# A change to a kernel

A Trainium2 kernel in raw Bass. Each change is traced through the code before it is run; then its result is given, and at the end why.

## The inputs

The reference program's inputs, by name, type and shape:

~~~text
L0_attn_x: float32 [2, 4096, 256]
L0_attn_f_in_proj: float32 [1024, 256]
L0_attn_f_conv_w: float32 [512, 1, 4]
L0_attn_f_conv_b: float32 [512]
L0_attn_f_x_proj: float32 [96, 512]
L0_attn_f_dt_w: float32 [512, 64]
L0_attn_f_dt_b: float32 [512]
L0_attn_f_A_log: float32 [512, 16]
L0_attn_f_D: float32 [512]
L0_attn_f_out_proj: float32 [256, 512]
L0_attn_b_in_proj: float32 [1024, 256]
L0_attn_b_conv_w: float32 [512, 1, 4]
L0_attn_b_conv_b: float32 [512]
L0_attn_b_x_proj: float32 [96, 512]
L0_attn_b_dt_w: float32 [512, 64]
L0_attn_b_dt_b: float32 [512]
L0_attn_b_A_log: float32 [512, 16]
L0_attn_b_D: float32 [512]
L0_attn_b_out_proj: float32 [256, 512]
L0_attn_ln_g: float32 [256]
L0_attn_ln_b: float32 [256]
L0_ffn_w1_w: float32 [1024, 256]
L0_ffn_w1_s: float32 [1024]
L0_ffn_w2_w: float32 [1024, 256]
L0_ffn_w2_s: float32 [1024]
L0_ffn_h1_w: float32 [1024, 1024]
L0_ffn_h1_s: float32 [1024]
L0_ffn_h2_w: float32 [1024, 1024]
L0_ffn_h2_s: float32 [1024]
L0_ffn_w3_w: float32 [256, 1024]
L0_ffn_w3_s: float32 [256]
L0_c: float32 [2, 256]
L0_wmod: float32 [256, 1536]
~~~

## The kernel

This version passes the check below. Parts that the changes do not touch are left out, as marked.

~~~python
from contextlib import ExitStack
import concourse.bass as bass
from concourse import mybir
F32 = mybir.dt.float32
F32R = mybir.dt.float32r
BF16 = mybir.dt.bfloat16
I32 = mybir.dt.int32
ALU = mybir.AluOpType
ACT = mybir.ActivationFunctionType
P = 128
BATCH, SEQ, DM = 2, 4096, 256
DI, DS, DCONV, DTR, DH = 512, 16, 4, 64, 1024
LNK = 7
T = 512
# ... lines 15 to 18 left out
TS = T // P
KM = DM // P
KI = DI // P
KH = DH // P
HALO = DCONV - 1
B0 = DTR
# ... lines 25 to 28 left out
NU = 2 * DS
J_LN, J_X, J_CONV, J_B, J_DT, J_Z = (0, 1), (2, 3, 4, 5), (6, 7, 8, 9), 10, (11, 12, 13, 14), (15, 16, 17, 18)
# ... lines 31 to 35 left out
AT_B, AT_C = 28, 36
NFB = 2
BANK = (0, 1, 0, 1, 0, 1, 0, 1, 0, 1, 1, 1, 1, 0, 1, 0, 1, 0, 1, 1, 0, 1, 0, 0, 0, 0, 0, 0)
START = {J_B: AT_B, J_C: AT_C, **{j: g for jobs, gs in AT.items() for j, g in zip(jobs, gs)}}
FIRST_Z = (56, 58, 51, 37)
FIRST_START = {**START, **dict(zip(J_Z, FIRST_Z))}
# ... lines 42 to 45 left out
FRONT = tuple(j for j in START if j not in TAIL and j not in MID)
NDA = 3
NH, NDBX = 8, 4
# ... lines 49 to 51 left out
A_UNITS = tuple(A_FIRST + A_STEP * i for i in range(NA))
B_UNITS = tuple(k for k in range(NU) if k not in A_UNITS)
NBU, NDG, DIAG = len(B_UNITS), 2, T + 1
D_UNITS = tuple(k for k in range(NU) if k not in P_UNITS)
ND, NP = len(D_UNITS), len(P_UNITS)
ACT_LAG, DVE_LAG = 3, 2
# ... lines 58 to 60 left out
AT_EXP = (51, 56)
AT_LNP = (51, 58)
NORM_STAT, NORM_AGGR, RSTD_S = 4, 5, 8
AT_XD = (13, 16, 18, 21)
ADD_S = (29, 0)
U_S = (30, 10)
BP = 4
NB = NU // BP
SINIT = 2
# ... lines 70 to 80 stand in the diff
    def __init__(self, ps, c, d):
        self.ps, self.c, self.d = ps, c, d
        self.batch = d % BATCH
        self.step = c + d // BATCH if isinstance(c, int) else c + (d // BATCH)
    def go(self, k):
        if isinstance(self.c, int):
            n = self.number() + k
            return Chunk(n // NCH, n % NCH // BATCH, n % BATCH)
        return Chunk(self.ps, self.c, self.d + k)
    def number(self):
        return NCH * self.ps + BATCH * self.c + self.d if isinstance(self.c, int) else None
    def first(self):
        return self.number() == 0
# ... lines 94 to 104 left out
def wait(eng, sem, value):
    if not (isinstance(value, int) and value <= 0):
        eng.wait_ge(sem, value)
def adaln_mamba_ffn(nc, a, out, yb_dram, yf_dram, xn_dram, b_dram, w_raw):
# ... lines 109 to 113 left out
    with ExitStack() as ctx:
        def sem(name):
            return ctx.enter_context(nc.semaphore(name))
        def sbuf(c, name, shape, dt=F32):
            return c.enter_context(nc.sbuf_tensor(name, shape, dt))
        bank = [ctx.enter_context(nc.psum_tensor(f"bank{i}", [P, T], F32)) for i in range(8)]
# ... lines 120 to 124 left out
        fcol = sbuf(ctx, "fcol", [P, 4, KH])
        any_odd = sbuf(ctx, "any_odd", [1, 1], I32)
# ... lines 127 to 129 left out
        with ExitStack() as early:
            passes = {n: sbuf(early, n, shape) for n, shape in (
                ("w_in", [P, KM, 2 * DI]), ("diag", [P, KI * DCONV, P]), ("dt0", [P, KI, T]), ("u0", [P, KI, T]),
                ("xx", [P, BATCH, TS, DM]), ("hT", [P, KM, T]), ("xpre", [P, KI, T + HALO]))}
# ... lines 134 to 142 left out
        sbuf(ctx, "rest", [P, KI, HALO])
        S = {n: sem(n) for n in SEM_NAMES}
        J = Join(S, x1, base, jx, jy, xn2, gain, norm_c, stat2, mvj, mv2)
        d_dram = nc.dram_tensor("d_dram", (BATCH, NA, P * DIAG), F32, kind="Internal").ap()
        c_dram = nc.dram_tensor("c_dram", (BATCH, DS, T), F32, kind="Internal").ap()
        mamba(nc, a, bank, ident, cols, mod, gain, norm_c, fcol, any_odd, passes, w1, w2, J, x_v, yb_v, yf_v, xn_v, b_dram,
              c_dram, d_dram, w_raw, S)
# ... lines 150 to 156 stand in the diff
    "c_fill", "d_zero", "d_init", "d_st", "d_in0", "d_in1", "a_fill", "weigh_d", "weigh_p", "turned", "skip", "y_turned", "y_evac",
    "y_out", "xn_in", "xn_out",
]
class Join:
    FJN, FLN = 10, 5
    def __init__(self, S, x1, base, jx, jy, xn, gain, norm_c, stat, mvj, mv):
        self.S, self.x1, self.base, self.jx, self.jy, self.xn = S, x1, base, jx, jy, xn
# ... lines 164 to 172 left out
    def make_base(self, dve, ch, step):
        S, q, base = self.S, ch.batch, self.base
# ... lines 175 to 177 left out
        if step == 1:
            dve.wait_ge(S["join"], ch.at(self.FJN, 1))
            dve.wait_ge(S["jx_in"], ch.at(16, 16))
            dve.tensor_tensor(base[:, :, :], base[:, :, :], self.jx[:, :, :], ALU.add).then_inc(S["join"], 1)
        if step == 2:
            dve.wait_ge(S["join"], ch.at(self.FJN, 2))
            dve.tensor_tensor(base[:, :, :], base[:, :, :], self.gains(2, q, TS), ALU.add).then_inc(S["join"], 1)
    def join(self, dve, ch, step):
        S, q, x1, mvj, stat = self.S, ch.batch, self.x1, self.mvj, self.stat
        if step == 0:
            dve.wait_ge(S["yf_in"], ch.at(16, 16))
            dve.sem_inc(S["go"], 1)
            dve.wait_ge(S["yb_in"], ch.at(16, 16))
            dve.sem_inc(S["go"], 1)
            dve.wait_ge(S["join"], ch.at(self.FJN, 3))
            dve.tensor_tensor(x1[:, q, :, :], x1[:, q, :, :], self.jy[:, :, :], ALU.add).then_inc(S["join"], 1)
        if step == 1:
# ... lines 195 to 199 left out
            dve.sem_inc(S["go"], 1)
# ... lines 201 to 204 left out
            dve.tensor_scalar(mvj[:, :, 2], mvj[:, :, 1], 1 / 16, EPS, ALU.mult, ALU.add).then_inc(S["join"], 1)
# ... lines 206 to 217 left out
    def norm(self, dve, ch, step, xn_free):
        S, q, x1, mv, stat = self.S, ch.batch, self.x1, self.mv, self.stat
        if step == 0:
            dve.wait_ge(S["join"], ch.at(self.FJN, self.FJN))
            dve.sem_inc(S["go"], 1)
            wait(dve, S["ln2"], ch.at(self.FLN, -1))
# ... lines 224 to 227 left out
            dve.sem_inc(S["go"], 1)
# ... lines 229 to 238 left out
    def powers(self, pool, ch):
        S, mvj, mv, norm_c = self.S, self.mvj, self.mv, self.norm_c
# ... lines 241 to 243 left out
        pool.tensor_tensor(mv[:, :, 3], mv[:, :, 1], norm_c[:, 0, :], ALU.add).then_inc(S["ln2"], 1)
# ... lines 245 to 248 left out
class Gains:
    BRANCH, FFN = 13, 8
    def __init__(self, pool, S, done):
        self.pool, self.S, self.n = pool, S, done
    def step(self, ins):
        self.n += 1
        ins.then_inc(self.S["gain_p"], 1)
        self.pool.wait_ge(self.S["gain_p"], self.n)
# ... lines 257 to 279 left out
def mamba(nc, a, bank, ident, cols, mod, gain, norm_c, fcol, any_odd, passes, w1, w2, J, x_v, yb_v, yf_v, xn_v, b_dram,
          c_dram, d_dram, w_raw, S):
    FB, DA, CB, YB = bank[0:2], bank[2:5], bank[5], bank[6:8]
    fill, drain = [S[f"fill{i}"] for i in range(NFB)], [S[f"drain{i}"] for i in range(NFB)]
    b_in, c_in, d_in = (S["b_in0"], S["b_in1"]), (S["c_in0"], S["c_in1"]), (S["d_in0"], S["d_in1"])
    PASS = ("b_", "f_")
    HW = 2 * P
    with ExitStack() as c:
# ... lines 288 to 299 left out
        xD = sb("xD", [P, KI, T])
# ... lines 301 to 307 left out
        uT = sb("uT", [P, TS, HW])
        dg = sb("dg", [P, NDG, TS, P])
        one_r = c.enter_context(nc.sbuf_tensor("m_one_r", [P, 1], BF16))
        odd_sum = sb("odd_sum", [1, 1])
        dbB = sb("dbB", [P, T])
        Ct = sb("Ct", [P, BATCH, TS, 2 * DS])
        Bs = sb("Bs", [P, 2, BP, T])
        Cs = sb("Cs", [P, 2, T])
        dBx = sb("dBx", [P, NDBX, 2, T])
        h = sb("h", [P, NH, 2, T])
        state = sb("state", [P, BATCH, NU, 2])
        acc = sb("acc", [P, TS, HW])
        ysb = sb("ysb", [P, TS, DM])
# ... lines 321 to 354 left out
        def wait_drained(eng, ch, i):
            b, k = job(ch, i)
            eng.wait_ge(drain[b], k + 1)
        def wait_free(eng, ch, i):
            b, k = job(ch, i)
            wait(eng, drain[b], k)
# ... lines 361 to 371 left out
        def weighed(k):
            return sum(j < k for j in (P_UNITS if k in P_UNITS else D_UNITS))
        def made(k):
            return sum(j < k for j in B_UNITS) if k >= 0 else sum(j < k + NU for j in B_UNITS) - NBU
        def dbx_ring(ch, k):
            return ch.at(NBU, made(k))
        pieces = []
        for name in FFN_WEIGHTS:
            rows_p = PIECE // a[name].shape[1] * P
# ... lines 381 to 396 stand in the diff
            if k == 1:
                return dt0[:, j, :]
# ... lines 399 to 404 left out
        def _(sp):
# ... lines 406 to 408 left out
            def load_out(ps):
                sp.dma_start(w_out[:, :, :], a[PASS[ps] + "out_projT"].rearrange("(k p) n -> p k n", p=P)
                             ).then_inc(S["w_out"], 16)
            def load_x(ch):
                if rev(ch):
                    wait(sp, S["ln"], ch.at(LNK, 0))
                    sp.dma_start(xy[:, :, :], x_v[ch.batch, ch.time(True)]).then_inc(S["x_in"], 16)
# ... lines 416 to 418 left out
                    sp.sem_inc(S["go"], 1)
                    sp.wait_ge(S["xn_out"], 16 * NCH)
                sp.sem_inc(S["go"], 1)
                sp.dma_start(xn[:, :, :], xn_v[ch.batch, ch.time(False)]).then_inc(S["xn_in"], 16)
            def store_xn(ch):
                sp.wait_ge(S["ln"], ch.at(LNK, 7))
                sp.dma_start(xn_v[ch.batch, ch.time(True)], xn[:, :, :]).then_inc(S["xn_out"], 16)
            def store_b(ch):
                wait_drained(sp, ch, J_B)
                sp.dma_start(b_dram[ch.batch], dbB[B0:B0 + DS, :]).then_inc(S["b_st"], 16)
                sp.dma_start(c_dram[ch.batch], dbB[B0 + DS:B0 + 2 * DS, :]).then_inc(S["b_st"], 16)
            def store_diagonals(ch):
                wait_drained(sp, ch, J_B)
                if ch.first():
                    sp.sem_inc(S["go"], 1)
                    sp.wait_ge(S["d_init"], 16 * BATCH * NA)
                s = B0 + A_FIRST - DS
                by_diagonal = d_dram[ch.batch].rearrange("i (p w) -> i p w", w=DIAG)
                for n in range(TS):
                    sp.dma_start(by_diagonal[:, :, n * P], dbB[s:s + A_STEP * (NA - 1) + 1:A_STEP, n * P:(n + 1) * P],
                                 allow_slow_non_contiguous=True).then_inc(S["d_st"], 16)
            def load_b(ch, j):
                wait(sp, S["dbx"], ch.at(NBU, made(BP * (j - 1))))
                if j == 0:
                    sp.sem_inc(S["go"], 1)
                    sp.wait_ge(S["b_st"], ch.at(32, 32))
                s = BP * j % DS
                sp.dma_start(Bs[:, j % 2, :, :], b_dram[ch.batch, s:s + BP, :].partition_broadcast(P)
                             ).then_inc(b_in[j % 2], 16)
            def load_c(ch, n):
                i = ch.at(NP, n)
                wait(sp, S["weigh_p"], i - 1)
                if n == 0:
                    sp.sem_inc(S["go"], 1)
                    sp.wait_ge(S["b_st"], ch.at(32, 32))
                sp.dma_start(Cs[:, i % 2, :], c_dram[ch.batch, P_UNITS[n] % DS, :].partition_broadcast(P)
                             ).then_inc(c_in[i % 2], 16)
            def load_d(ch, i):
                n = ch.at(NA, i)
                wait(sp, S["a_fill"], 2 * (n - NDG + 1))
                if i == 0:
                    sp.sem_inc(S["go"], 1)
                    sp.wait_ge(S["d_st"], ch.at(64, 64))
                sp.dma_start(dg[:, n % NDG, :, :], d_dram[ch.batch, i, 0:P * T].rearrange("(p t c) -> p t c", t=TS, c=P)
                             ).then_inc(d_in[n % NDG], 16)
            def store_y(ch):
                wait_drained(sp, ch, J_OUT[0])
                sp.sem_inc(S["go"], 1)
                wait_drained(sp, ch, J_OUT[1])
                y_v = yb_v if rev(ch) else yf_v
                sp.dma_start(y_v[ch.batch, ch.time(rev(ch))], ysb[:, :, :]).then_inc(S["y_out"], 16)
            def prologue(ch):
# ... lines 471 to 473 left out
                load_x(ch)
                for k in range(KM):
# ... lines 476 to 507 stand in the diff
                wait_filled(sp, ch, J_Z[-1])
                sp.sem_inc(S["go"], 1)
                sp.wait_ge(S["dbx"], ch.at(NBU, 0))
                sp.sem_inc(S["go"], 1)
# ... lines 512 to 515 left out
                for i, name in enumerate(("ln_g", "ln_b", "w3_s")):
                    sp.dma_start(lng[:, i, :], a[name].partition_broadcast(P)).then_inc(S["lng_in"], 16)
# ... lines 518 to 520 left out
                sp.wait_ge(S["w_raw"], 16 * sum(w.shape[0] // RAW_ROWS for w in w_raw.values()))
# ... lines 522 to 524 left out
            def body(ch):
                if ch.last():
                    wait_filled(sp, ch, J_Z[-1])
                    load_front(1)
                if ch.ps == 1 and ch.number() == NCH + 1:
                    wait_filled(sp, ch.go(-2), J_OUT[1])
# ... lines 531 to 538 stand in the diff
                    load_ffn(ch)
                load_b(ch, 2)
# ... lines 541 to 548 stand in the diff
                if norms(ch, 2):
                    store_xn(ch.go(2))
                load_c(ch, 7)
                load_b(ch, 6)
                if has(ch, 1):
                    store_b(ch.go(1))
                load_d(ch, 2)
                load_c(ch, 8)
                load_c(ch, 9)
                load_d(ch, 3)
                load_b(ch, 7)
# ... lines 560 to 563 left out
                load_d(ch, 4)
                if has(ch, 1):
                    store_diagonals(ch.go(1))
                    load_b(ch.go(1), 0)
                    load_b(ch.go(1), 1)
# ... lines 569 to 572 left out
        def _(pe):
# ... lines 574 to 584 left out
            def front(ch, g):
                q = ch.batch
# ... lines 587 to 594 left out
                for m in range(KI):
# ... lines 596 to 613 left out
                    if g == AT_DT[m]:
                        if m == 0:
                            wait_drained(pe, ch, J_B)
# ... lines 617 to 623 left out
                if g == AT_C:
                    rows = B0 + 2 * DS
                    wait_drained(pe, ch, J_B)
# ... lines 627 to 643 left out
            def fill_a(ch, g):
                for i, k in enumerate(A_UNITS):
# ... lines 646 to 653 left out
                    pe.wait_ge(S["scan"], tile - NDA + 1)
# ... lines 655 to 677 left out
            def spread_c(ch, k):
# ... lines 679 to 683 left out
                wait(pe, S["weigh_d"], ch.at(ND, n))
                s = DS + k % DS
                for t in range(TS):
                    mm = pe.matmul(CB[:, t * P:(t + 1) * P], Ct[:, ch.batch, t, s:s + 1].broadcast_to((P, P)), ident[:, :],
                                   start=True, stop=True, is_transpose=True)
                mm.then_inc(S["c_fill"], 1)
            def turn_h(ch, k, b):
                s = k % DS
                if b == 0:
                    if s == 0:
                        wait(pe, S["y_evac"], ch.at(4, 2 * (k // DS)))
# ... lines 695 to 698 left out
                for t in range(2):
                    for m in range(2):
                        o = t * HW + m * P
                        tok = (2 * b + t) * P
                        mm = pe.matmul(YB[b][:, o:o + P], h[:, k % NH, m, tok:tok + P], ident[:, :],
# ... lines 704 to 707 left out
            def turn_skip(ch, half):
                pe.wait_ge(S["skip"], ch.at(KI, 2 * half + 2))
                for t in range(TS):
                    for m in range(2):
                        o = t % 2 * HW + m * P
                        mm = pe.matmul(YB[t // 2][:, o:o + P], xD[:, 2 * half + m, t * P:(t + 1) * P], ident[:, :],
                                       start=False, stop=True, is_transpose=True, skip_group_check=True)
                mm.then_inc(S["y_turned"], 1)
            def body(ch):
                for k in range(NU):
                    spread = unit(ch, k - W_LAG)
# ... lines 719 to 724 stand in the diff
                            turn_h(*done, b)
                            if b == 1 and done[1] % DS == DS - 1:
                                turn_skip(done[0], done[1] // DS)
# ... lines 728 to 737 left out
            def sum_odd(n):
                for i in (2 * n, 2 * n + 1):
                    pe.wait_ge(S["p_ne"], i + 1)
                    for o in (0, T):
                        mm = pe.matmul(YB[1][0:1, :], one_r[:, :], flags(i)[:, o:o + T], start=(i == 0 and o == 0),
                                       stop=(i == 2 * NPIECE - 1 and o == T))
                    mm.then_inc(S["p_sum"], 1)
            def prologue(ch):
                pe.wait_ge(S["const"], 5)
                pe.sem_inc(S["go"], 1)
                pe.wait_ge(S["silu_c"], 1)
                pe.sem_inc(S["go"], 1)
                pe.wait_ge(S["wm_in"], 32)
                for j in range(4):
                    for k in range(KM):
                        mm = pe.matmul(YB[0][:, 2 * j:2 * j + 2], wm_first(k)[:, j * P:(j + 1) * P], cs[:, k, :],
                                       start=(k == 0), stop=(k == KM - 1))
# ... lines 755 to 762 stand in the diff
                    k = g - at
                    if not 0 <= k < KM:
# ... lines 765 to 769 left out
                            pe.sem_inc(S["go"], 1)
# ... lines 771 to 796 left out
        def _(act):
            def front(ch, g):
                q = ch.batch
                cv = cols[:, ch.ps, :]
# ... lines 801 to 813 stand in the diff
                for k in range(KM):
                    if g == AT_LN[k]:
                        if ch.first() and k == 0:
                            act.wait_ge(S["mod"], 2)
                            act.sem_inc(S["go"], 1)
# ... lines 819 to 822 left out
                for m in range(KI):
                    if g == AT_X[m] + KM - 1:
                        if m == 0:
                            wait(act, S["halo"], ch.at(2, -2))
# ... lines 827 to 831 left out
                        if m == KI - 1:
                            for i in (KI - 2, KI - 1):
# ... lines 834 to 837 left out
                    if g == AT_CONV[m] + DCONV - 1:
                        wait_filled(act, ch, J_CONV[m])
                        b = BANK[J_CONV[m]]
# ... lines 841 to 846 stand in the diff
                if g == AT_B + KI - 1:
                    wait(act, S["b_st"], ch.at(32, 0))
                    if not ch.first():
                        act.sem_inc(S["go"], 1)
                        act.wait_ge(S["d_st"], ch.at(64, 0))
                    rows = B0 + 2 * DS
                    wait_filled(act, ch, J_B)
                    act.copy(dbB[0:rows, :], FB[BANK[J_B]][0:rows, :]).then_inc(drain[BANK[J_B]], 1)
                if g == AT_C:
                    rows = B0 + 2 * DS
                    wait(act, S["c_fill"], ch.at(ND, -ND))
                    wait_filled(act, ch, J_C)
                    turned = FB[BANK[J_C]][:, 0:TS * rows].rearrange("p (t s) -> p t s", s=rows)
                    act.copy(Ct[:, q, :, :], turned[:, :, B0:]).then_inc(drain[BANK[J_C]], 1)
                for m in range(KI):
# ... lines 862 to 867 left out
            def xi_silu(ch, g):
                for half in range(2):
                    if g == AT_XI[half]:
                        if half == 0:
                            wait(act, S["u_ready"], ch.at(2, 0))
# ... lines 873 to 875 left out
                        act.activation(xi[:, m:m + 2, :], u[ch.batch][:, m:m + 2, :], ACT.Silu).then_inc(S["xi"], 1)
            def scale_skip(ch, g):
                for m in range(KI):
                    if g == AT_XD[m]:
                        if m == 0:
                            act.wait_ge(S["xi"], ch.at(2, 2))
                            act.sem_inc(S["go"], 1)
                            wait(act, S["y_turned"], ch.at(2, 0))
                        col = COL_D + m
                        act.activation(xD[:, m, :], xi[:, m, :], ACT.Copy, scale=cols[:, ch.ps, col:col + 1]
# ... lines 886 to 903 left out
                    act.sem_inc(S["go"], 1)
                    wait_filled(act, before[0], J_Y[before[1] + 1])
                    act.sem_inc(S["go"], 1)
# ... lines 907 to 910 left out
            def tail(ch, g):
                for i in range(2):
                    if g == AT_OUT[i] + 3 + ACT_LAG:
                        if i == 0:
                            wait(act, S["y_out"], ch.at(16, 0))
# ... lines 916 to 919 left out
            def norm_x(ch):
                wait(act, S["xn_out"], ch.at(16, 0))
                if not ch.first():
                    act.sem_inc(S["go"], 1)
                    wait_filled(act, ch.go(-1), J_LN[1])
                    act.sem_inc(S["go"], 1)
# ... lines 926 to 929 left out
            def decay(ch, k):
                j, m = divmod(k, 2)
                half, s = divmod(j, DS)
                if s == 0 and m == 0:
                    if ch.first() and half == 0:
                        act.wait_ge(S["a_cols"], 3)
                        act.sem_inc(S["go"], 1)
                    act.wait_ge(S["dt_done"], ch.at(2, half + 1))
                if j in A_UNITS:
                    if m == 0:
                        act.wait_ge(S["turned"], ch.at(NU, j - NH + 1))
                    out = h[:, j % NH, m, :]
                else:
                    wait(act, S["scan"], ch.at(STEPS, k - NDA + 1))
                    out = DA[ch.at(STEPS, k) % NDA][:, :]
                m += 2 * half
                col = COL_A + m * DS + s
                act.activation(out, dt[ch.batch][:, m, :], ACT.Exp, scale=cols[:, ch.ps, col:col + 1]
                               ).then_inc(S["da"], 1)
            def keep_uT(ch, k):
                for m in range(2):
                    if k == AT_UT[m] + ACT_LAG:
                        wait_filled(act, ch, J_UT[m])
                        wait(act, S["a_fill"], ch.at(2 * NA, 0))
                        b = BANK[J_UT[m]]
                        act.copy(uT[:, :, m * P:(m + 1) * P], FB[b][:, :].rearrange("p (t n) -> p t n", n=P)
                                 ).then_inc(drain[b], 1)
            def rows(g):
                for e, at in enumerate(AT_ROWS):
                    if g != at + KM - 1 + ACT_LAG:
# ... lines 960 to 972 left out
                    ins.then_inc(drain[R_BANK], 1)
            copies = [(w_raw[name][r:r + RAW_ROWS], a[name][r:r + RAW_ROWS]) for name in w_raw
# ... lines 975 to 981 stand in the diff
                        evacuate(ch.go(-1), 1)
                    keep_uT(ch, k)
# ... lines 984 to 996 left out
                        if old:
                            keep_state(old[0], old[1] // 2)
# ... lines 999 to 1008 stand in the diff
                act.activation(cs[:, :, :], ct[:, :, :], ACT.Silu).then_inc(S["silu_c"], 1)
                norm_x(ch)
                act.wait_ge(S["cols_in"], 32)
# ... lines 1012 to 1019 stand in the diff
                        for d in range(2):
                            act.activation(cols[:, d, COL_A:], cols[:, d, COL_A:], ACT.Exp).then_inc(S["a_cols"], 1)
                        act.wait_ge(S["a_cols"], 2)
                        act.activation(cols[:, :, COL_A:], cols[:, :, COL_A:], ACT.Copy, scale=-1.0).then_inc(S["a_cols"], 1)
            def flush(ch):
                keep_state(ch, DS - 1)
# ... lines 1026 to 1030 left out
        def _(pool):
            def norm(ch):
                pool.wait_ge(S["ln"], ch.at(LNK, 2))
                pool.tensor_tensor(mv[:, :, 2], mv[:, :, 1], norm_c[:, 0, :], ALU.add).then_inc(S["ln"], 1)
# ... lines 1035 to 1040 left out
            def add_dt(ch, half):
                q = ch.batch
# ... lines 1043 to 1045 left out
                    pool.sem_inc(S["go"], 1)
                pool.wait_ge(S["sp_ln"], ch.at(2, half + 1))
                pool.tensor_tensor(dt[q][:, m, :], dt[q][:, m, :], u[q][:, m, :], ALU.add).then_inc(S["dt_done"], 1)
            def make_u(ch, half):
                q = ch.batch
# ... lines 1051 to 1053 left out
            def weigh_b(ch, k):
                if k not in B_UNITS:
                    return
                half, s = divmod(k, DS)
                m = slice(2 * half, 2 * half + 2)
                if k == next(i for i in B_UNITS if i // BP == k // BP):
                    j = k // BP
# ... lines 1061 to 1069 stand in the diff
                pool.tensor_tensor(dBx[:, dbx_ring(ch, k) % NDBX, :, :], u[ch.batch][:, m, :],
                                   Bs[:, k // BP % 2, k % BP, :].unsqueeze(1).broadcast_to((P, 2, T)),
                                   ALU.mult).then_inc(S["dbx"], 1)
            def weigh_c(ch, k):
# ... lines 1074 to 1077 left out
                pool.wait_ge(S["save"], ch.at(DS, k // 2 + 1))
# ... lines 1079 to 1081 left out
            def make_diag(k):
                if k == 0:
                    wait_drained(pool, Chunk(0, NC - 1, 1), J_CONV[-1])
                    pool.sem_inc(S["go"], 1)
                for i in range(DCONV * k, DCONV * k + DCONV):
                    ins = pool.tensor_scalar(diag[:, i, :], ident[:, :], cols[:, 1, COL_CW + i:COL_CW + i + 1], None, ALU.mult)
                if i == KI * DCONV - 1:
                    ins.then_inc(S["init"], 1)
            def body(ch):
                for k in range(NU):
                    weigh_b(ch, k)
                    old = unit(ch, k - W_LAG)
                    if old:
# ... lines 1095 to 1101 stand in the diff
                    if k == ADD_S[0] and has(ch, 1):
                        add_dt(ch.go(1), 0)
                    if norms(ch, 2) and k == RSTD_S:
# ... lines 1105 to 1107 left out
            def prologue(ch):
# ... lines 1109 to 1114 left out
                pool.affine_select(out=ident[:, :], in_=ident[:, :], compare_op=ALU.not_equal, fill=1.0, base=0,
# ... lines 1116 to 1120 left out
            def flush(ch):
                for k in range(NU - W_LAG, NU):
                    weigh_c(ch, k)
                pool.wait_ge(S["skip"], ch.at(KI, KI))
                pool.sem_inc(S["go"], 1)
                pool.wait_ge(S["lng_in"], 64)
                pool.sem_inc(S["go"], 1)
# ... lines 1128 to 1134 left out
        def _(dve):
            def norm(ch, slot):
                if slot == NORM_STAT:
                    dve.wait_ge(S["x_in"], ch.at(16, 16))
                    wait(dve, S["ln"], ch.at(LNK, 0))
# ... lines 1140 to 1144 left out
                    dve.sem_inc(S["go"], 1)
# ... lines 1146 to 1148 left out
            def gate(ch, g, m):
                q = ch.batch
# ... lines 1151 to 1155 left out
            def scan(ch, k, m):
                q = ch.batch
                i = 2 * k + m
                if m == 0:
                    wait(dve, S["turned"], ch.at(NU, k - NH + 1))
                    if k in B_UNITS:
# ... lines 1162 to 1168 stand in the diff
                o, da = h[:, k % NH, m, flip(ch)], DA[ch.at(STEPS, i) % NDA][:, flip(ch)]
                if k in A_UNITS:
                    dve.wait_ge(S["a_fill"], ch.at(2 * NA, 2 * A_UNITS.index(k) + m + 1))
                    decays, share = o, da
                else:
                    decays, share = da, dBx[:, dbx_ring(ch, k) % NDBX, m, flip(ch)]
                dve.tensor_tensor_scan(o, decays, share, initial, ALU.mult, ALU.add).then_inc(S["scan"], 1)
            def weigh_c(ch, k):
                if k not in D_UNITS:
                    return
                dve.wait_ge(S["save"], ch.at(DS, k // 2 + 1))
# ... lines 1180 to 1182 left out
            def body(ch):
                for k in range(NU):
                    for m in range(2):
                        g = 2 * k + m
                        scan(ch, k, m)
                        if has(ch, -1):
                            for i in (2, 3):
# ... lines 1190 to 1205 stand in the diff
                dve.memset(one_r[:, :], 1.0).then_inc(S["odd"], 1)
                for s in range(NU):
                    norm(ch, s)
                dve.wait_ge(S["cols_in"], 32)
                for k in range(KI * DCONV):
                    ins = dve.tensor_scalar(diag[:, k, :], ident[:, :], cols[:, 0, COL_CW + k:COL_CW + k + 1], None, ALU.mult)
                ins.then_inc(S["init"], 1)
                dve.wait_ge(S["mod_mm"], 1)
# ... lines 1214 to 1220 stand in the diff
                            for b in range(BATCH):
                                last = dve.tensor_scalar(cbc[:, k, b, :], ident[:, :], 0.0, cs[:, k, b:b + 1], ALU.mult, ALU.add)
                        last.then_inc(S["bcast_c"], 1)
# ... lines 1224 to 1235 stand in the diff
                x1_first = Chunk(0, 0, 0)
                J.join(dve, x1_first, 0)
                J.join(dve, x1_first, 1)
# ... lines 1239 to 1246 left out
def ffn(nc, a, sem, sbuf, bank, ident, mod, gain, fcol, any_odd, w1, w2, hT, ot, J, w_raw, SM, x_v, xn_v, yb_v, yf_v, out_v):
# ... lines 1248 to 1254 left out
    with ExitStack() as c:
# ... lines 1256 to 1265 left out
        S = {n: c.enter_context(nc.semaphore("f_" + n)) for n in
             ("go", "fin", "o_out", "hi", "lo",
              *(f"w_in{i}" for i in range(len(weights))),
              *(f"fill{i}" for i in range(NBK)), *(f"drain{i}" for i in range(NBK)))}
# ... lines 1270 to 1273 left out
        def job(ch, i):
            if F_LN <= i < F_LN + KM:
                i = i - F_LN - KM if ch.first() else i - FJOBS
# ... lines 1277 to 1288 left out
        def wait_drained(eng, ch, i):
            b, k = job(ch, i)
            eng.wait_ge(drain[b], k + 1)
        def wait_free(eng, ch, i):
            b, k = job(ch, i)
            wait(eng, drain[b], k)
# ... lines 1295 to 1298 left out
        def _(sp):
            def load_base(ch):
                wait(sp, S["join"], ch.at(FJN, 0))
                J.load_base(sp, (ch.batch, ch.time(False)), xn_v, x_v)
            def load_y(ch):
                if ch.number() >= BATCH:
                    sp.wait_ge(S["fin"], ch.go(-BATCH).at(2, 2))
                    sp.sem_inc(S["go"], 1)
                wait(sp, S["join"], ch.at(FJN, 4 - FJN))
                J.load_y(sp, (ch.batch, ch.time(False)), yf_v, yb_v)
            def body(ch):
# ... lines 1310 to 1314 left out
                sp.sem_inc(S["go"], 1)
                sp.dma_start(out_v[ch.batch, ch.time(False)], ot[:, :, :]).then_inc(S["o_out"], 16)
            load_base(Chunk(0, 0, 1))
            for i, name in enumerate(("ln_g", "ln_b", "w3_s")):
                sp.dma_start(ot[:, i, :], a[name].partition_broadcast(P)).then_inc(SM["lng_in"], 16)
# ... lines 1320 to 1326 left out
        def _(pe):
# ... lines 1328 to 1355 left out
                        pe.sem_inc(S["go"], 1)
                        pe.wait_ge(SM["w2_in"], 16)
                        pe.sem_inc(S["go"], 1)
# ... lines 1359 to 1384 left out
            odd = pe.value_load(any_odd[:, :])
# ... lines 1386 to 1390 left out
        def _(act):
            def evacuate(ch, i, j, dst, func, **args):
# ... lines 1393 to 1395 left out
                wait(act, S["lo"], tile(ch, j) + 1 - XR)
# ... lines 1397 to 1402 left out
            def body(ch):
# ... lines 1404 to 1406 left out
                for m in range(KH):
# ... lines 1408 to 1414 left out
                    act.activation(s1[:, m % 2, :], bank[b][:, :], ACT.Silu, scale=fcol[:, 0, m:m + 1]).then_inc(drain[b], 1)
# ... lines 1416 to 1427 left out
        def _(pool):
            pool.wait_ge(SM["lng_in"], 64 + 48)
            for k in range(KM):
                pool.sem_inc(S["go"], 1)
# ... lines 1432 to 1440 left out
        def _(dve):
# ... lines 1442 to 1453 left out
            def body(ch):
                q = ch.batch
                for m in range(KH + 1):
                    if m < KH:
# ... lines 1458 to 1461 left out
                        wait(dve, S["lo"], tile(ch, X_12 + m) + 1 - XR)
# ... lines 1463 to 1467 left out
                for m in range(KH):
                    rest(ch, X_H1 + m, F_H1 + m, gb[:, :, m, :])
                    if ch.first() and m == 0:
                        dve.wait_ge(SM["gain_p"], 2 * Gains.BRANCH)
                        for step in range(3):
                            J.make_base(dve, ch.go(1), step)
                    elif not ch.last():
                        first = 1 if ch.first() else 0
# ... lines 1476 to 1483 left out
                if ch.first():
                    dve.wait_ge(SM["gain_p"], 2 * (Gains.BRANCH + Gains.FFN))
                    dve.sem_inc(S["go"], 1)
                for i in range(2):
# ... lines 1488 to 1490 left out
                    wait(dve, S["o_out"], ch.at(16, 0))
# ... lines 1492 to 1494 left out
                    dve.tensor_tensor(o, o, x1[:, q, 2 * i:2 * i + 2, :], ALU.add).then_inc(S["fin"], 1)
# ... lines 1496 to 1529 left out
    b = nc.dram_tensor("b_dram", (BATCH, DS, T), F32, kind="Internal").ap()
# ... lines 1531 to 1535 left out
~~~

## The check

Each version is built for the chip and then run in the instruction-level simulator with its race detector on. The run must end, and the outputs must be finite and agree with the reference within bounds. A version can fail by a data race, a semaphore race, a deadlock, NaN or inf, wrong values, a read of memory that it has not written, or a refusal by the build. The simulator fills memory that was never written with NaN and refuses most reads of bytes that still belong to an earlier tile. The race detector takes semaphore waits and drains, with what follows from them, as order. Queue order serves between TensorE's matmuls and transposes, except in the row-tile case below; on another engine it does not order a compute instruction's write after an earlier compute instruction's read, whatever the distance. It also counts as data races, when nothing orders them, two engines on one PSUM bank and 32-partition quadrant, reads included; two matmuls from different row tiles of one tiling mode into one bank and quadrant; and two Pool instructions in which different Q7 cores both read or both write the same 16 partitions, the cores being counted from each operand's start partition. A wait on an engine's compute instruction covers its earlier compute instructions. Most reads of SBUF or PSUM bytes last written under another tensor's name are refused, padding included.

## Change 1, to the kernel above

~~~diff
--- before.py
+++ after.py
@@ -70,11 +70,15 @@
 FFN_WEIGHTS = ("w1T", "w2T", "h1T", "h2T", "w3T")
 PIECE, HALF = 2 * DH, DH
 NPIECE = sum(k * n for k, n in ((DM, DH), (DM, DH), (DH, DH), (DH, DH), (DH, DM))) // (P * PIECE)
-PBUF = (0, 1, 2, 3, 4, 5, 0, 1, 2, 3, 0)
-P_HELD = tuple(max((k for k in range(n) if PBUF[k] == PBUF[n]), default=None) for n in range(NPIECE))
-CAST_AT = (4, 7, 9, 13, 17, 22, 30, 35, 38, 40, 43)
-SUM_AT = (10, 10, 18, 18, 27, 28, 33, 36, 41, 43, 48)
-XN1_AT, A_AT = 28, 50
+P_Z, P_B, P_H, P_DT, P_U, P_XD = (0, 1), (2, 3), (4, 5, 6, 7), 8, 9, 10
+NROUND = 3
+CAST_AT = {0: 6, 1: 15, 2: 16, 3: 20, 4: 27, 5: 32, 9: 53, 10: 59}
+SUM_AT = (35, 35, 35, 35, 39, 41, 45, 50, 60)
+LATE_ODD, ODD_UNIT = {1: 9, 2: 10}, 4
+LATE_SUM = {2: 9, 3: 10}
+XN1_AT, A_AT, B_LOAD_AT, DECAY_AT = 53, 40, 39, 46
+FIRST_EXP, FIRST_LNP = (39, 56), (39, 58)
+FIRST_ADD = 2
 SA, CA, GA, SB_, CB_, GB = range(6)
 RAW_ROWS = 128
 class Chunk:
@@ -150,7 +154,7 @@
         ffn(nc, a, sem, sbuf, bank, ident, mod, gain, fcol, any_odd, w1, w2, hT2, ot, J, w_raw, S, x_v, xn_v, yb_v, yf_v, out_v)
 SEM_NAMES = [
     "w_raw", "ct_in", "cols_in", "wm_in", "lng_in", "wm2_in", "const", "silu_c", "bcast_c", "mod_mm", "mod", "a_cols",
-    *(f"p_in{i}" for i in range(6)), "p_cast", "p_ne", "p_sum", "odd", "gain_p",
+    *(f"p_in{i}" for i in range(11)), "p_cast", "p_ne", "p_sum", "odd", "gain_p",
     "w1_in", "w2_in", "yf_in", "yb_in", "jn_in", "jx_in", "join", "ln2",
     "w_in", "w_out", "init", "go", "x_in", "ln", "fill0", "fill1", "drain0", "drain1", "halo", "xi", "z",
     "sp_exp", "sp_ln", "dt_done", "u_ready", "b_st", "b_in0", "b_in1", "c_in0", "c_in1", "da", "dbx", "scan", "save",
@@ -381,16 +385,20 @@
             for r in range(0, a[name].shape[0], rows_p):
                 pieces.append(a[name][r:r + rows_p].rearrange("(p k) n -> p (k n)", p=P))
         def piece(n):
-            b = PBUF[n]
-            if b < 4:
-                return h[:, 2 * b:2 * b + 2, :, :].rearrange("p a b t -> p (a b t)")
-            return Bs[:, b - 4, :, :].rearrange("p s t -> p (s t)")
+            if n in P_H:
+                b = 2 * P_H.index(n)
+                return h[:, b:b + 2, :, :].rearrange("p a b t -> p (a b t)")
+            if n in P_B:
+                return Bs[:, P_B.index(n), :, :].rearrange("p s t -> p (s t)")
+            if n in P_Z:
+                return z[:, P_Z.index(n), :, :].rearrange("p k t -> p (k t)")
+            return {P_DT: dt[1], P_U: u[1], P_XD: xD}[n][:, :, :].rearrange("p k t -> p (k t)")
         def half_piece(i):
             return piece(i // 2)[:, i % 2 * HALF:(i % 2 + 1) * HALF]
         def flags(i):
             return half_piece(i).bitcast(BF16)[:, 0:HALF]
         def rounded(i):
-            return dBx[:, i % NDBX, :, :].rearrange("p b t -> p (b t)").bitcast(F32R)
+            return (ysb, acc, uT)[i % NROUND][:, :, :].rearrange("p s n -> p (s n)").bitcast(F32R)
         def wm_first(k):
             return (u[1], xD)[k][:, 0, :]
         def wm(k, j):
@@ -476,32 +484,23 @@
                     sp.dma_start(wm_first(k), a["wmod"][k * P:(k + 1) * P, 0:T]).then_inc(S["wm_in"], 16)
                 load_front(0)
                 def load_piece(n):
-                    if P_HELD[n] is not None:
-                        sp.wait_ge(S["p_sum"], 2 * P_HELD[n] + 2)
-                    sp.dma_start(piece(n), pieces[n]).then_inc(S[f"p_in{PBUF[n]}"], 16)
+                    if n == P_U:
+                        sp.wait_ge(S["mod_mm"], 1)
+                    sp.dma_start(piece(n), pieces[n]).then_inc(S[f"p_in{n}"], 16)
                 for n in range(3):
                     load_piece(n)
                 load_x(ch.go(1))
                 for n in range(3, 6):
                     load_piece(n)
                 store_xn(ch)
-                load_out(0)
-                sp.dma_start(fcol[:, :, :], a["ffn_cols"]).then_inc(S["lng_in"], 16)
+                for n in range(6, NPIECE):
+                    load_piece(n)
+            def zero_diagonals():
                 sp.wait_ge(S["d_zero"], 1)
                 for b in range(BATCH):
                     for i in range(NA):
                         sp.dma_start(d_dram[b, i, 0:P * T].rearrange("(p t c) -> p t c", t=TS, c=P), dg[:, 0, :, :]
                                      ).then_inc(S["d_init"], 16)
-                for n in range(6, 10):
-                    load_piece(n)
-                store_xn(ch.go(1))
-                load_piece(10)
-                store_b(ch)
-                store_diagonals(ch)
-                for j in range(2):
-                    sp.wait_ge(S["p_sum"], 2 * PBUF.index(4 + j) + 2)
-                    sp.sem_inc(S["go"], 1)
-                    load_b(ch, j)
             def load_ffn(ch):
                 wait_filled(sp, ch, J_Z[-2])
                 sp.sem_inc(S["go"], 1)
@@ -531,8 +530,14 @@
                     load_out(1)
                 load_c(ch, 0)
                 load_c(ch, 1)
-                load_d(ch, 0)
-                load_d(ch, 1)
+                if ch.first():
+                    zero_diagonals()
+                    store_xn(ch.go(1))
+                    load_out(0)
+                    sp.dma_start(fcol[:, :, :], a["ffn_cols"]).then_inc(S["lng_in"], 16)
+                else:
+                    load_d(ch, 0)
+                    load_d(ch, 1)
                 if has(ch, 2):
                     load_x(ch.go(2))
                 if not has(ch, 1):
@@ -541,8 +546,13 @@
                 load_c(ch, 2)
                 load_b(ch, 3)
                 load_c(ch, 3)
+                if ch.first():
+                    store_diagonals(ch)
                 load_c(ch, 4)
                 load_b(ch, 4)
+                if ch.first():
+                    load_d(ch, 0)
+                    load_d(ch, 1)
                 load_c(ch, 5)
                 load_b(ch, 5)
                 load_c(ch, 6)
@@ -719,6 +729,8 @@
                     if spread:
                         spread_c(*spread)
                     done = unit(ch, k - T_LAG)
+                    if ch.first() and k in LATE_SUM:
+                        sum_odd(LATE_SUM[k])
                     for b in range(2):
                         fill_a(ch, 2 * k + b)
                         if done:
@@ -755,8 +767,8 @@
                 mm.then_inc(S["mod_mm"], 1)
                 for g in range(STEPS):
                     front(ch, g)
-                    for n in range(NPIECE):
-                        if g == SUM_AT[n]:
+                    for n, at in enumerate(SUM_AT):
+                        if g == at:
                             sum_odd(n)
             def rows(g):
                 for e, at in enumerate(AT_ROWS):
@@ -801,13 +813,13 @@
                 for half in range(2):
                     m = 2 * half
                     o = u[q][:, m:m + 2, :]
-                    if g == AT_EXP[half]:
+                    if g == (FIRST_EXP if ch.first() else AT_EXP)[half]:
                         if half == 0:
                             act.preload_act_table_set("natural_log_exp_and_others")
                         for i in (m, m + 1):
                             wait_drained(act, ch, J_DT[i])
                         act.activation(o, o, ACT.Exp, scale=-1.0).then_inc(S["sp_exp"], 1)
-                    if g == AT_LNP[half]:
+                    if g == (FIRST_LNP if ch.first() else AT_LNP)[half]:
                         act.wait_ge(S["sp_exp"], ch.at(2, half + 1))
                         act.activation(o, o, ACT.Ln, bias=1.0).then_inc(S["sp_ln"], 1)
                 g -= ACT_LAG
@@ -841,6 +853,9 @@
                         act.activation(u[q][:, m, :], FB[b][:, :], ACT.Identity,
                                        bias=cv[:, COL_CB + m:COL_CB + m + 1]).then_inc(drain[b], 1)
                     if g == (FIRST_Z if ch.first() else AT_Z)[m] + KM - 1:
+                        if ch.first() and m == FIRST_Z.index(min(FIRST_Z)):
+                            act.wait_ge(S["p_sum"], 2 * P_Z[-1] + 2)
+                            act.sem_inc(S["go"], 1)
                         wait_filled(act, ch, J_Z[m])
                         b = BANK[J_Z[m]]
                         act.copy(z[:, q, m, :], FB[b][:, :]).then_inc(drain[b], 1)
@@ -975,7 +990,8 @@
                       for r in range(0, a[name].shape[0], RAW_ROWS)]
             def body(ch):
                 for k in range(STEPS):
-                    decay(ch, k)
+                    if not ch.first() or k >= NDA:
+                        decay(ch, k)
                     if ch.first() and k % 2 == 0 and k // 2 < len(copies):
                         act.dma_start(*copies[k // 2]).then_inc(S["w_raw"], 16)
                     if k == EVAC[1] and has(ch, -1):
@@ -999,10 +1015,13 @@
                     if k == AT_XN and norms(ch, 2):
                         norm_x(ch.go(2))
             def round_piece(n):
-                act.wait_ge(S[f"p_in{PBUF[n]}"], 16 * (sum(b == PBUF[n] for b in PBUF[:n]) + 1))
+                act.wait_ge(S[f"p_in{n}"], 16)
                 for i in (2 * n, 2 * n + 1):
                     act.sem_inc(S["go"], 1)
-                    wait(act, S["p_ne"], i + 1 - NDBX)
+                    wait(act, S["p_ne"], i + 1 - NROUND)
+                    if n > 1 and n - 1 not in CAST_AT:
+                        act.sem_inc(S["go"], 1)
+                        act.wait_ge(S["p_cast"], 2 * n)
                     act.copy(rounded(i), half_piece(i)).then_inc(S["p_cast"], 1)
             def prologue(ch):
                 act.wait_ge(S["ct_in"], 16)
@@ -1012,8 +1031,23 @@
                 for g in range(STEPS):
                     front(ch, g)
                     xi_silu(ch, g)
-                    if g in CAST_AT:
-                        round_piece(CAST_AT.index(g))
+                    for n, at in CAST_AT.items():
+                        if g == at:
+                            round_piece(n)
+                    if g == AT_B + KI - 1 + ACT_LAG:
+                        wait_drained(act, ch, J_B)
+                        act.dma_start(b_dram[ch.batch], dbB[B0:B0 + DS, :]).then_inc(S["b_st"], 16)
+                        act.dma_start(c_dram[ch.batch], dbB[B0 + DS:B0 + 2 * DS, :]).then_inc(S["b_st"], 16)
+                    if g == B_LOAD_AT:
+                        act.wait_ge(S["p_sum"], 2 * P_B[-1] + 2)
+                        act.sem_inc(S["go"], 1)
+                        act.wait_ge(S["b_st"], 32)
+                        for j in range(2):
+                            act.dma_start(Bs[:, j, :, :], b_dram[ch.batch, BP * j:BP * j + BP, :].partition_broadcast(P)
+                                          ).then_inc(b_in[j], 16)
+                    if g == DECAY_AT:
+                        for k in range(NDA):
+                            decay(ch, k)
                     if g == XN1_AT:
                         norm_x(ch.go(1))
                     if g == A_AT:
@@ -1061,9 +1095,6 @@
                     pool.wait_ge(b_in[j % 2], ch.at(8 * NB, 16 * (j // 2) + 16))
                 if s == 0:
                     pool.wait_ge(S["u_ready"], ch.at(2, half + 1))
-                if ch.first() and k < NDBX:
-                    pool.sem_inc(S["go"], 1)
-                    pool.wait_ge(S["p_ne"], 2 * NPIECE)
                 held = unit(ch, B_UNITS[made(k) - NDBX] - (NU if made(k) < NDBX else 0))
                 if held:
                     pool.wait_ge(S["scan"], held[0].at(STEPS, 2 * held[1] + 2))
@@ -1095,7 +1126,7 @@
                         weigh_c(*old)
                     if ch.last() and k < KI:
                         make_diag(k)
-                    if k == ADD_S[1]:
+                    if k == (FIRST_ADD if ch.first() else ADD_S[1]):
                         add_dt(ch, 1)
                     if k == U_S[1]:
                         make_u(ch, 1)
@@ -1162,7 +1193,7 @@
                         dve.wait_ge(S["dbx"], dbx_ring(ch, k) + 1)
                 if ch.first() and i == 0:
                     dve.sem_inc(S["go"], 1)
-                    dve.wait_ge(S["p_sum"], 2 * NPIECE)
+                    dve.wait_ge(S["p_sum"], 2 * P_H[-1] + 2)
                     dve.sem_inc(S["go"], 1)
                 dve.wait_ge(S["da"], ch.at(STEPS, i + 1))
                 initial = 0.0 if ch.opens() else state[:, q, k, m:m + 1]
@@ -1190,16 +1221,33 @@
                                 gate(ch.go(-1), g, i)
                         for i in range(2):
                             gate(ch, g, i)
+                    if ch.first() and k in LATE_ODD:
+                        find_odd(LATE_ODD[k])
+                    if ch.first() and k == ODD_UNIT:
+                        any_rounded()
                     old = unit(ch, k - W_LAG)
                     if old:
                         weigh_c(*old)
                     if norms(ch, 2):
                         norm(ch.go(2), k)
             def find_odd(n):
+                if n not in CAST_AT:
+                    dve.wait_ge(S[f"p_in{n}"], 16)
+                    for i in (2 * n, 2 * n + 1):
+                        dve.sem_inc(S["go"], 1)
+                        dve.wait_ge(S["p_ne"], i + 1 - NROUND)
+                        dve.tensor_copy(rounded(i), half_piece(i)).then_inc(S["p_cast"], 1)
                 for i in (2 * n, 2 * n + 1):
                     dve.wait_ge(S["p_cast"], i + 1)
                     w = half_piece(i)
                     dve.tensor_tensor(flags(i), w, rounded(i).bitcast(F32), ALU.not_equal).then_inc(S["p_ne"], 1)
+            def any_rounded():
+                dve.wait_ge(S["p_sum"], 2 * NPIECE)
+                dve.tensor_reduce(odd_sum[:, :], YB[1][0:1, :], mybir.AxisListType.X, ALU.add).then_inc(S["odd"], 1)
+                dve.wait_ge(S["odd"], 2)
+                dve.tensor_scalar(odd_sum[:, :], odd_sum[:, :], 0.0, None, ALU.not_equal).then_inc(S["odd"], 1)
+                dve.wait_ge(S["odd"], 3)
+                dve.tensor_copy(any_odd[:, :], odd_sum[:, :]).then_inc(S["odd"], 1)
             def prologue(ch):
                 dve.memset(no_halo[:, :, :], 0.0).then_inc(S["init"], 1)
                 dve.wait_ge(S["const"], 5)
@@ -1214,7 +1262,7 @@
                 dve.tensor_copy(mod[:, 0:4, :], YB[0][:, 0:8].rearrange("p (j b) -> p j b", b=BATCH)).then_inc(S["mod"], 1)
                 dve.wait_ge(S["mod"], 1)
                 dve.tensor_scalar(mod[:, 2:4, :], mod[:, 2:4, :], 1.0, None, ALU.add).then_inc(S["mod"], 1)
-                for n in range(NPIECE):
+                for n in range(NPIECE - len(LATE_ODD)):
                     find_odd(n)
                     if n == 2:
                         for k in range(KM):
@@ -1224,12 +1272,6 @@
                     if n == 3:
                         for s in range(NU):
                             norm(ch.go(1), s)
-                dve.wait_ge(S["p_sum"], 2 * NPIECE)
-                dve.tensor_reduce(odd_sum[:, :], YB[1][0:1, :], mybir.AxisListType.X, ALU.add).then_inc(S["odd"], 1)
-                dve.wait_ge(S["odd"], 2)
-                dve.tensor_scalar(odd_sum[:, :], odd_sum[:, :], 0.0, None, ALU.not_equal).then_inc(S["odd"], 1)
-                dve.wait_ge(S["odd"], 3)
-                dve.tensor_copy(any_odd[:, :], odd_sum[:, :]).then_inc(S["odd"], 1)
             def flush(ch):
                 for k in range(NU - W_LAG, NU):
                     weigh_c(ch, k)
~~~

### Trace

1. Hunks in order.
 - Constants: piece buffers, `NROUND = 3`, `CAST_AT` (pieces 0-5, 9, 10), nine-entry `SUM_AT`, `LATE_ODD = {1: 9, 2: 10}`, `LATE_SUM = {2: 9, 3: 10}`, `DECAY_AT = 46`.
 - Semaphores: eleven `p_in`.
 - `piece`/`rounded`: pieces in z, Bs, h, dt[1], u[1], xD; rounded halves in ysb, acc, uT instead of dBx.
 - SP: no reuse waits; diagonal zeroing, fcol, w_out, second `store_xn`, `store_diagonals` and first `load_d` move into body.
 - PE: sums 9 and 10 move into body.
 - ACT: earlier Exp/Ln, a `p_sum` guard before z, decays 0-2 moved to the prologue, stores of B and loads of Bs moved here, new waits in `round_piece`.
 - Pool: the `p_ne` wait before dBx goes; `add_dt(ch, 1)` moves to unit 2.
 - DVE: `p_sum` guard lowered to 16; casts of 6-8, `find_odd(9)`, `find_odd(10)` and `any_rounded` placed on this engine or in body.

2. Piece count and shapes. NPIECE = (262144·2 + 1048576·2 + 262144)/262144 = 11, so pieces are 0..10 and halves 0..21. Each piece holds 2048 fp32 per partition. z[:, b] is 4·512, Bs[:, j] is 4·512, h takes 2·2·512, and dt[1], u[1], xD are 4·512 each. A half is 1024, and ysb, acc, uT are 4·256. All sizes match.

3. Is u[1] or xD overwritten while `wm_first` still uses it? `if n == P_U: sp.wait_ge(S["mod_mm"], 1)` precedes piece 9, and piece 10 follows on the same SP stream, past the same wait. Those two buffers close. The first region of `wm` for k = 0 is left out.

4. Bs. ACT loads it after `p_sum` ≥ 8, which covers pieces 2 and 3, and after `b_st` ≥ 32. SP's `load_b(ch, 2)` has no `b_st` wait of its own, but `load_c(ch, 0)` ahead of it waits for 32. The two issuers of b_in[0] are ordered: SP waits for dbx of earlier units, and Pool waited b_in ≥ 16 before those. Closed.

5. Diagonals. SP zeroes d_dram from dg[:, 0], then `store_diagonals` waits d_init, then `load_d` waits d_st ≥ 64 and refills dg. Would unit scans starve meanwhile? The source row `B0 + A_FIRST - DS` must be a B row, so A_FIRST ≥ 16. `load_d(ch, 0)` sits after `load_b(ch, 4)`, which needs only dbx of units below 12. No A unit is needed before that.

6. xD and u[1] at their next writers. ACT writes xD at body step 13, behind `decay(ch, 13)`, which waits scan ≥ 11. DVE issues scan 11 after unit 4, where `any_rounded` waited `p_sum` ≥ 22. That orders xD. z waits `p_sum` ≥ 4 before its first evacuation, at m = 3 (start 37), and h waits 16 before scan 0. The exact conv start for u[1] is left out.

7. Cast order across two engines. Counter `p_cast` must be i + 1 after half i. DVE casts 12..17 after `find_odd(5)` saw `p_cast` ≥ 12. ACT's piece 9 waits `p_cast` ≥ 18 because 8 is not in CAST_AT. The counter order holds, so no two increments are confused.

8. Rounded buffer reuse: `wait(act, S["p_ne"], i + 1 - NROUND)`. Values by half:
 - Piece 9 at g = 53: i = 18 needs p_ne ≥ 16; i = 19 needs 17.
 - Piece 10 at g = 59: i = 20 needs 18; i = 21 needs 19.

 DVE's prologue runs `for n in range(NPIECE - len(LATE_ODD))`, n = 0..8, and leaves p_ne at exactly 18. So i = 18, 19 and 20 go through. The nineteenth increment belongs to half 18, inside `find_odd(9)`, which is in the DVE body.

9. Can DVE reach `find_odd(9)` while ACT stands at g = 59 of its prologue? In `body`, the call is guarded by `k in LATE_ODD`, so it runs at k = 1, and it stands after the loop over m, hence after scans with i = 2k + m = 0, 1, 2, 3. Each scan has `dve.wait_ge(S["da"], ch.at(STEPS, i + 1))`. For chunk 0 these are 1, 2, 3 and 4.

10. Who gives da? `decay` alone does on the printed lines, once per call. The ACT prologue at g = 46 runs `for k in range(NDA): decay(ch, k)`, three calls, so da = 3. The body skips these with `if not ch.first() or k >= NDA`, and gives da = 4 at k = 3. That is after the prologue, hence after `round_piece(10)` at g = 59 on the same instruction stream.

11. Could something else release it? STEPS spans two per unit, 64, and FIRST_Z reaches evacuation at 58 + 1 + 3 = 62, so g = 59 is run. The `wait` helper skips only values ≤ 0, and 19 is not one. p_ne is incremented only in `find_odd`, in order. Thus ACT waits for p_ne 19; DVE, which owes it, waits at scan(0, unit 1, m = 1) for da 4; ACT owes that later. The cycle involves two engines only and depends on no timing.

12. Other waits in the prologue leading there. DVE's first scan needs `p_sum` ≥ 16, given by PE's sum of piece 7 at g = 50. Decay 0 needs a_cols ≥ 3, set at A_AT = 40, and dt_done ≥ 1 after Ln at g = 39. Whether J_DT is drained by then is in lines left out. If it were not, ACT would stop there instead, with the same class of failure.

13. YB[1]. PE's late sums at units 2 and 3 accumulate there, and `any_rounded` reads it at unit 4. The order against `turn_h` rests on left-out lines 695-698 and on T_LAG, but execution stops before that point.

14. Weighing: the removed reuse waits have replacements in the places traced. The certain fault is the cycle of steps 8 to 10: half 21 needs p_ne 19, scan 3 needs da 4, and neither can come first. It is expected on every schedule, before any output is written, so the forecast is a deadlock.

Verdict before the run: it deadlocks (chance of passing: 4 in 100).

### Result

The version deadlocked.

~~~text
DeadlockException: Deadlock detected!
simulate(): machine quiescent with 21 timeline(s) still parked — deadlock:
  core 0 I-101: parked on SemWait { wait: SyncWait { sync_type: semaphore, id: 170, ant_name: Some("weigh_p"), wait_mode: sem_ge_imm, wait_value: Some(1), wait_reg: None }, receive_overhead_ns: 0 }
  core 0 I-21835: parked on SemWait { wait: SyncWait { sync_type: semaphore, id: 124, ant_name: Some("p_ne"), wait_mode: sem_ge_imm, wait_value: Some(19), wait_reg: None }, receive_overhead_ns: 8 }
  core 0 I-2548: parked on SemWait { wait: SyncWait { sync_type: semaphore, id: 144, ant_name: Some("drain0"), wait_mode: sem_ge_imm, wait_value: Some(9), wait_reg: None }, receive_overhead_ns: 29 }
  core 0 I-30548: parked on SemWait { wait: SyncWait { sync_type: semaphore, id: 160, ant_name: Some("scan"), wait_mode: sem_ge_imm, wait_value: Some(4), wait_reg: None }, receive_overhead_ns: 35 }
[cut]
~~~

## Trying a fix

Steps 8 to 10 found this cycle. The message's `p_ne` wait for 19 is ACT's cast of half 21. `LATE_ODD` puts `find_odd(9)` behind scan 3, which needs `da` 4, beyond the three prologue decays. It must stand behind at most scan 2; unit 0 keeps it in the body.

~~~diff
--- before.py
+++ after.py
@@ -75,5 +75,5 @@
 CAST_AT = {0: 6, 1: 15, 2: 16, 3: 20, 4: 27, 5: 32, 9: 53, 10: 59}
 SUM_AT = (35, 35, 35, 35, 39, 41, 45, 50, 60)
-LATE_ODD, ODD_UNIT = {1: 9, 2: 10}, 4
+LATE_ODD, ODD_UNIT = {0: 9, 2: 10}, 4
 LATE_SUM = {2: 9, 3: 10}
 XN1_AT, A_AT, B_LOAD_AT, DECAY_AT = 53, 40, 39, 46
~~~

After unit 0 only scans 0 and 1 precede `find_odd(9)`, and they need `da` 2, given at g = 46. Halves 18 and 19 are cast at g = 53, so `p_ne` reaches 20 and ACT passes 19. `find_odd(10)` then finds `p_cast` 22. PE's sums keep their order. The remaining risk is a fault hidden so far: YB[1] against `turn_h`, reuse of uT or u[1], or the moved SP loads, which rest on left-out lines. Chance of passing: 62 in 100.

The patched version passed the check.

The run confirms that the order of calls is cured in the simulator; the patched version was not run on a chip. No wait was added. Scans 2 and 3 now stand behind `find_odd(9)`, hence behind ACT's casts at g = 53. "is ACT's cast of half 21" reads too much: the message names no engine, and PE's `sum_odd(9)` also waits for 19. No other place needs mending on the printed lines.

## Why change 1 failed

The rule comes from the code: a wait cannot be met when its increment lies behind a wait on the waiter's own later instruction. Before the change, DVE's prologue ran `find_odd` for all eleven pieces, ahead of each scan and so of each wait on `da`. A chip would hang too; the Trainium skill's page on debugging hangs names an unsatisfiable set of semaphore waits as a cause.

The trace in hindsight. The forecast was right, by the real cause; steps 8 to 10 decided it, and the message confirms the value 19.

Step 1 has a slip: the first chunk's `load_d(ch, 0)` and `load_d(ch, 1)` were already in SP's body and only move later there. Nothing in the forecast rests on that slip.

The runs settle step 12's doubt: the patched version has the same J_DT waits and the same decays in ACT's prologue and it ends, so the left-out J_DT drains do not stop ACT. Steps 3, 6 and 13 rested in part on left-out lines (the `wm` region and u[1]'s next writer, `turn_h`); the passing run reports no fault there.

To carry over. When checks on a ring of buffers move from one engine's prologue into its body, count the increments that still come before the body and compare them with the last wait in the other engine's prologue. Then follow what each moved call must wait for from that same engine.
